# A change to a kernel

A Trainium2 kernel in raw Bass. Each change is traced through the code before it is run; then its result is given, and at the end why.

## The reference

~~~python
import numpy as np
import jax
import jax.numpy as jnp
def _softmax(x, axis=-1):
    return jax.nn.softmax(x, axis=axis)
def _gelu(x):
    return jax.nn.gelu(x, approximate=True)
def _silu(x):
    return jax.nn.silu(x)
def _sigmoid(x):
    return jax.nn.sigmoid(x)
def _layernorm(x, axis=-1, eps=1e-05):
    m = jnp.mean(x, axis=axis, keepdims=True)
    v = jnp.var(x, axis=axis, keepdims=True)
    return (x - m) / jnp.sqrt(v + eps)
def _scatter_add(tgt, idx, src, axis=0):
    return tgt.at[idx].add(src)
def _segment_sum(src, seg, n):
    return jax.ops.segment_sum(src, seg, n)
kernel_name = 'mk_adj_resnorm_d1_adj_r2_f619af'
def setup_inputs(seed: int=0):
    np.random.seed(seed)
    _w = jnp.asarray
    def _rec_inputs():
        import jax
        import jax.numpy as jnp
        _gk = jax.random.key(seed)
        x = -0.0002928 + 1 * jax.random.normal(jax.random.fold_in(_gk, 1), (8, 1024, 128), jnp.float32)
        _w = (1.0 + jnp.arange(1024, dtype=jnp.float32)) ** (-0.5)
        _w = _w / _w.mean()
        _pij = jnp.clip(0.015625 * _w[:, None] * _w[None, :], 0.0, 1.0)
        _a = jax.random.uniform(jax.random.fold_in(_gk, 2), (8, 1024, 1024)) < _pij
        adj = _a.astype(jnp.int32)
        return (x, adj)
    x, adj = _rec_inputs()
    def _L0_gnn_setup():
        import jax, jax.numpy as jnp
        import numpy as np
        B, N, D_IN, D_OUT, R = (8, 1024, 128, 128, 4)
        key = jax.random.key(seed)
        k1, k2, k3, k4 = jax.random.split(key, 4)
        x = jax.random.normal(k1, (B, N, D_IN), dtype=jnp.float32)
        adj = jnp.zeros((1,), dtype=jnp.float32)
        relation = jax.random.randint(k2, (B, N, N), 0, R + 1, dtype=jnp.int32)
        weight = jax.random.normal(k3, (R, D_IN, D_OUT), dtype=jnp.float32) * 0.05
        bias = jax.random.normal(k4, (D_OUT,), dtype=jnp.float32) * 0.05
        return {'x': x, 'adj': adj, 'relation': relation, 'weight': weight, 'bias': bias}
    _L0_gnn_all = _L0_gnn_setup()
    _L0_gnn_in = {k: v for k, v in _L0_gnn_all.items() if k in ('adj', 'weight', 'bias')}
    del _L0_gnn_all
    return {'x': x, 'adj': adj, 'L0_gnn_adj': _L0_gnn_in['adj'], 'L0_gnn_weight': _L0_gnn_in['weight'], 'L0_gnn_bias': _L0_gnn_in['bias']}
def reference(x, adj, L0_gnn_adj, L0_gnn_weight, L0_gnn_bias):
    import jax
    import jax.numpy as jnp
    def _L0_gnn_ref(x, adj, relation, weight, bias):
        import jax, jax.numpy as jnp
        import numpy as np
        B, N, D_IN, D_OUT, R = (8, 1024, 128, 128, 4)
        rel_ids = jnp.arange(1, weight.shape[0] + 1, dtype=relation.dtype)
        masks = (relation[None] == rel_ids[:, None, None, None]).astype(x.dtype)
        h = jnp.einsum('rbnm,bmd->rbnd', masks, x)
        y = jnp.einsum('rbnd,rdo->bno', h, weight)
        return y + bias
    x = _layernorm(x + _L0_gnn_ref(x, L0_gnn_adj, adj, L0_gnn_weight, L0_gnn_bias), axis=-1)
    return x
_drawn_inputs = setup_inputs
def setup_inputs(seed=0):
    import zlib
    import numpy as np
    out = dict(_drawn_inputs(seed))
    spreads = {}
    factors = {}
    for name, (base, spread) in spreads.items():
        noise = np.random.default_rng([zlib.crc32(name.encode()), seed]).standard_normal(out[name].shape)
        drawn = base * np.exp(spread * noise) if base else spread * noise
        out[name] = jnp.asarray(drawn.astype(out[name].dtype))
    for name, factor in factors.items():
        out[name] = (out[name] * factor).astype(out[name].dtype)
    return out
~~~

## The kernel

This version passes the check below.

~~~python
import concourse.bass as bass
from concourse import mybir
from contextlib import ExitStack
WORD = 4
CH = 4
PARTS = 3
ONE_BITS = 0x38
OTHER_BITS = 0xFFFFFFFF ^ (ONE_BITS * 0x01010101)
def relational_layer(nc, x, adj, weight, bias, out):
    fp32, bf16, fp8 = mybir.dt.float32, mybir.dt.bfloat16, mybir.dt.float8e4
    i32, u32 = mybir.dt.int32, mybir.dt.uint32
    ALU, ACT, AX = mybir.AluOpType, mybir.ActivationFunctionType, mybir.AxisListType
    B, N, D = x.shape
    R = weight.shape[0]
    P = 128
    TILES = N // P
    J = N // (WORD * P)
    O = TILES // CH
    HT = 2 * O
    UNITS = CH * B
    HALVES = 2 * B
    NADJ = 8
    NX = 5
    NMASK = 4
    NMT = 6
    NTOTAL = 3
    NBANK = 2
    NTP = 4
    NY = 2
    BANK = 512
    EPS = 1e-5
    LAST = B - 1
    x_p = x.rearrange("b (p t) d -> b p (t d)", p=P)
    out_p = out.rearrange("b (p t) d -> b p (t d)", p=P)
    adj_p = adj.rearrange("b (p c o) m -> b c p (o m)", p=P, c=CH)
    ctx = ExitStack()
    with ctx:
        def sb(name, shape, dt):
            return ctx.enter_context(nc.sbuf_tensor(name, shape, dt))
        def pb(name, shape, dt):
            return ctx.enter_context(nc.psum_tensor(name, shape, dt))
        def sem(name):
            return ctx.enter_context(nc.semaphore(name))
        adj_sb = sb("adj_sb", [P, NADJ, O * N], i32)
        mask = sb("mask", [P, NMASK, O * N], fp8)
        maskT = sb("maskT", [P, NMT, J, O, P, WORD], fp8)
        x_sb = sb("x_sb", [P, NX, TILES, D], fp32)
        x_rest = sb("x_rest", [P, 2, TILES, D], fp32)
        x_fine = sb("x_fine", [P, 2, TILES, D], bf16)
        x_bias = sb("x_bias", [P, 2, TILES, D], fp32)
        h_sb = sb("h_sb", [P, 2, HT, P], fp32)
        w_sb = sb("w_sb", [P, R, D], fp32)
        bias_sb = sb("bias_sb", [P, D], fp32)
        identity = sb("identity", [P, P], fp32)
        ones = sb("ones", [P, P], fp32)
        power = sb("power", [P, TILES], fp32)
        total = sb("total", [P, NTOTAL, TILES, D], fp32)
        stats = sb("stats", [P, 2, TILES, 6], fp32)
        mean_var = sb("mean_var", [P, 2, TILES, 2], fp32)
        var_eps = sb("var_eps", [P, 2, TILES], fp32)
        minus_mean = sb("minus_mean", [P, 2, TILES], fp32)
        scale = sb("scale", [P, 2, TILES], fp32)
        shift = sb("shift", [P, 2, TILES], fp32)
        out_sb = sb("out_sb", [P, B, TILES, D], fp32)
        h_all = out_sb[:, B - R:B]
        seen = sb("seen", [P, BANK], u32)
        above = sb("above", [P, 2], fp32)
        scratch = sb("scratch", [P, 1], fp32)
        flag = sb("flag", [1, 1], i32)
        h_ps = pb("h_ps", [P, NBANK, BANK], fp32)
        y_ps = pb("y_ps", [P, NY, HT, D], fp32)
        tp_ps = pb("tp_ps", [P, NTP, BANK], fp32)
        weights_loaded = sem("weights_loaded")
        bias_loaded = sem("bias_loaded")
        const_set = sem("const_set")
        x_loaded = [sem(f"x_loaded{s}") for s in range(NX)]
        adj_loaded = [sem(f"adj_loaded{s}") for s in range(NADJ)]
        masked = sem("masked")
        turned = sem("turned")
        evacuated = sem("evacuated")
        collected = sem("collected")
        rest_made = sem("rest_made")
        x_split = sem("x_split")
        biased = sem("biased")
        multiplied = sem("multiplied")
        h_copied = sem("h_copied")
        projected = sem("projected")
        added = sem("added")
        measured = sem("measured")
        aggregated = sem("aggregated")
        var_ready = sem("var_ready")
        negated = sem("negated")
        scaled = sem("scaled")
        shifted = sem("shifted")
        normed = sem("normed")
        act_normed = sem("act_normed")
        stored = sem("stored")
        flag_step = sem("flag_step")
        flag_counted = sem("flag_counted")
        flag_ready = sem("flag_ready")
        g_loaded = sem("g_loaded")
        g_rest_made = sem("g_rest_made")
        g_split = sem("g_split")
        g_masked = sem("g_masked")
        g_turned = sem("g_turned")
        g_evacuated = sem("g_evacuated")
        g_multiplied = sem("g_multiplied")
        g_h_copied = sem("g_h_copied")
        g_projected = sem("g_projected")
        g_added = sem("g_added")
        g_measured = sem("g_measured")
        g_aggregated = sem("g_aggregated")
        g_var_ready = sem("g_var_ready")
        g_scaled = sem("g_scaled")
        g_normed = sem("g_normed")
        g_stored = sem("g_stored")
        ALL = slice(0, TILES)
        HALF = [slice(0, HT), slice(HT, TILES)]
        QUARTER = [slice(c * O, (c + 1) * O) for c in range(CH)]
        def flat(tiles):
            return tiles.rearrange("p t d -> p (t d)")
        def upper(values):
            return values.bitcast(bf16).rearrange("p t (d two) -> p t two d", two=2)[:, :, 1, :]
        def load_adj(eng, b, ch, slot, done):
            eng.dma_start(adj_sb[:, slot], adj_p[b, ch]).then_inc(done, 16)
        def load_x(eng, b, slot, done):
            eng.dma_start(flat(x_sb[:, slot]), x_p[b]).then_inc(done, 16)
        def store(eng, b, place, tiles, done):
            eng.dma_start(out_p[b][:, tiles.start * D:tiles.stop * D], flat(out_sb[:, place, tiles])).then_inc(done, 16)
        def take_rest(eng, x_slot, slot, done):
            eng.tensor_tensor(x_rest[:, slot], x_sb[:, x_slot], upper(x_sb[:, x_slot]), ALU.subtract).then_inc(done, 1)
        def take_fine(eng, slot, done):
            eng.tensor_tensor(x_fine[:, slot], x_rest[:, slot], upper(x_rest[:, slot]), ALU.subtract).then_inc(done, 1)
        def add_bias(x_slot, slot, done):
            nc.gpsimd.tensor_tensor(x_bias[:, slot], x_sb[:, x_slot],
                                    bias_sb[:, :].unsqueeze(1).to_broadcast([P, TILES, D]), ALU.add).then_inc(done, 1)
        def convert_chunk(slot, done):
            nc.scalar.activation(mask[:, slot % NMASK], adj_sb[:, slot % NADJ], ACT.Copy, saturate=False).then_inc(done, 1)
        def turn_words(slot, bank, done):
            words = mask[:, slot].bitcast(fp32).rearrange("p (o k j) -> p o j k", o=O, j=J)
            for j in range(J):
                for o in range(O):
                    place = (j * O + o) * P
                    last = nc.tensor.transpose(tp_ps[:, bank, place:place + P], words[:, o, j], identity[:, :])
            last.then_inc(done, 1)
        def evacuate(bank, place, done):
            nc.vector.tensor_copy(maskT[:, place].rearrange("k j o p e -> k (j o p e)").bitcast(u32),
                                  tp_ps[:, bank].bitcast(u32)).then_inc(done, 1)
        def part_products(part, x_slot, slot, places, bank):
            n = (places.stop - places.start) * O * P
            for t in range(TILES):
                x_t = (upper(x_sb[:, x_slot]), upper(x_rest[:, slot]), x_fine[:, slot])[part][:, t, :]
                m_t = maskT[:, places, t // WORD, :, :, t % WORD].rearrange("k c o p -> k c (o p)")
                last = nc.tensor.matmul(h_ps[:, bank, 0:n], x_t, m_t,
                                        start=(part == 0 and t == 0), stop=(part == PARTS - 1 and t == TILES - 1))
            return last
        def project(h_of, y, relations, tiles, done, by):
            for n, s in enumerate(range(tiles.start, tiles.stop)):
                for r in range(relations):
                    last = nc.tensor.matmul(y[:, n, :], h_of(r)[:, s], w_sb[:, r, :],
                                            start=(r == 0), stop=(r == relations - 1))
            last.then_inc(done, by)
        def measure_rows(slot, place, tiles, done, by):
            for s in range(tiles.start, tiles.stop):
                last = nc.vector.bn_stats(stats[:, slot, s, :], total[:, place, s, :])
            last.then_inc(done, by)
        def aggregate_rows(slot, tiles, done, by):
            for s in range(tiles.start, tiles.stop):
                last = nc.vector.bn_aggr(mean_var[:, slot, s, :], stats[:, slot, s, :])
            last.then_inc(done, by)
        def lift_variance(slot, tiles, done, by):
            nc.vector.tensor_scalar(var_eps[:, slot, tiles], mean_var[:, slot, tiles, 1], EPS, None, ALU.add).then_inc(done, by)
        def row_scales(slot, tiles, done, by):
            nc.gpsimd.tensor_tensor(scale[:, slot, tiles], var_eps[:, slot, tiles], power[:, tiles], ALU.pow).then_inc(done, by)
        def normalize(b, slot, place, tiles, done, by):
            for s in tiles:
                last = nc.vector.tensor_scalar(out_sb[:, b, s, :], total[:, place, s, :], mean_var[:, slot, s, 0:1],
                                               scale[:, slot, s:s + 1], ALU.subtract, ALU.mult)
            last.then_inc(done, by)
        block = ctx.enter_context(nc.Block())
        @block.sync
        def _(sp):
            def load_unit(u):
                if u >= NADJ:
                    sp.wait_ge(masked, u - NADJ + 1)
                load_adj(sp, u // CH, u % CH, u % NADJ, adj_loaded[u % NADJ])
            def load_batch(b):
                if b >= NX:
                    sp.wait_ge(multiplied, CH * (b - NX + 1))
                    sp.wait_ge(biased, b - NX + 1)
                load_x(sp, b, b % NX, x_loaded[b % NX])
            load_unit(0)
            load_batch(0)
            load_unit(1)
            sp.dma_start(bias_sb[:, :], bias.unsqueeze(0).to_broadcast([P, D])).then_inc(bias_loaded, 16)
            load_unit(2)
            sp.dma_start(w_sb[:, 0, :], weight[0]).then_inc(weights_loaded, 16)
            for u in range(3, UNITS):
                load_unit(u)
                if u == 3:
                    load_batch(1)
                if u % CH == 1 and u // CH + 1 < B:
                    load_batch(u // CH + 1)
            for b in range(LAST):
                sp.wait_ge(normed, CH * (b + 1))
                sp.wait_ge(act_normed, CH * (b + 1))
                store(sp, b, b, ALL, stored)
            sp.wait_ge(normed, CH * LAST + 2)
            sp.wait_ge(act_normed, CH * LAST + 2)
            store(sp, LAST, LAST, HALF[0], stored)
            for c in range(2):
                sp.wait_ge(normed, CH * LAST + 3 + c)
                sp.wait_ge(act_normed, CH * LAST + 3 + c)
                store(sp, LAST, LAST, QUARTER[2 + c], stored)
            sp.wait_ge(flag_ready, 1)
            again = sp.value_load(flag[0:1, 0:1], min_val=0, max_val=P)
            sp.wait_ge(stored, 16 * (LAST + 3))
            with sp.If(again > 0):
                sp.dma_start(w_sb[:, 1:R, :], weight[1:R].rearrange("r d o -> d r o")).then_inc(weights_loaded, 16)
                sp.sem_inc(g_stored, 16)
                with sp.Fori(0, B) as b:
                    sp.wait_ge(g_stored, 16 * (b + 1))
                    load_x(sp, b, 0, g_loaded)
                    for ch in range(CH):
                        load_adj(sp, b, ch, ch, g_loaded)
                    sp.wait_ge(g_normed, b + 1)
                    store(sp, b, 0, ALL, g_stored)
                sp.wait_ge(g_stored, 16 * (B + 1))
            sp.end_ifs()
        @block.gpsimd
        def _(pool):
            nc.gpsimd.memset(power[:, :], -0.5).then_inc(const_set, 1)
            nc.gpsimd.memset(ones[:, :], 1.0).then_inc(const_set, 1)
            pool.wait_ge(const_set, 2)
            nc.gpsimd.affine_select(identity[:, :], ones[:, :], [[-1, P]], ALU.is_equal, 0.0, base=0,
                                    channel_multiplier=1).then_inc(const_set, 1)
            def rest(b):
                pool.wait_ge(x_loaded[b % NX], 16 * (b // NX + 1))
                if b >= 2:
                    pool.wait_ge(multiplied, CH * (b - 1))
                else:
                    pool.wait_ge(x_split, 1)
                take_rest(nc.gpsimd, b % NX, b % 2, rest_made)
            def fine(b):
                pool.wait_ge(rest_made, b + 1)
                take_fine(nc.gpsimd, b % 2, x_split)
            def bias_on(b):
                pool.wait_ge(x_loaded[b % NX], 16 * (b // NX + 1))
                if b >= 2:
                    pool.wait_ge(added, CH * (b - 1))
                add_bias(b % NX, b % 2, biased)
            def scales(b, tiles, count, by):
                pool.wait_ge(var_ready, count)
                if b >= 2:
                    pool.wait_ge(normed, CH * (b - 1))
                    pool.wait_ge(act_normed, CH * (b - 1))
                row_scales(b % 2, tiles, scaled, by)
                nc.gpsimd.tensor_scalar(minus_mean[:, b % 2, tiles], mean_var[:, b % 2, tiles, 0], -1.0, 0.0,
                                        ALU.mult, ALU.add).then_inc(negated, by)
                pool.wait_ge(scaled, count)
                pool.wait_ge(negated, count)
                nc.gpsimd.tensor_tensor(shift[:, b % 2, tiles], minus_mean[:, b % 2, tiles], scale[:, b % 2, tiles],
                                        ALU.mult).then_inc(shifted, by)
            def scales_half(hf):
                scales(hf // 2, HALF[hf % 2], 2 * (hf + 1), 2)
            pool.wait_ge(bias_loaded, 16)
            bias_on(0)
            for b in range(B):
                if b + 1 < B:
                    rest(b + 1)
                if b >= 1:
                    scales_half(2 * b - 1)
                if b + 1 < B:
                    fine(b + 1)
                    bias_on(b + 1)
                scales_half(2 * b)
            for c in range(2):
                scales(LAST, QUARTER[2 + c], 2 * (HALVES - 1) + c + 1, 1)
            pool.wait_ge(flag_ready, 1)
            again = pool.value_load(flag[0:1, 0:1], min_val=0, max_val=P)
            with pool.If(again > 0):
                with pool.Fori(0, B) as b:
                    pool.wait_ge(g_loaded, 16 * (1 + CH) * (b + 1))
                    take_rest(nc.gpsimd, 0, 0, g_rest_made)
                    add_bias(0, 0, g_split)
                    pool.wait_ge(g_rest_made, b + 1)
                    take_fine(nc.gpsimd, 0, g_split)
                    pool.wait_ge(g_var_ready, b + 1)
                    row_scales(0, ALL, g_scaled, 1)
            pool.end_ifs()
        @block.scalar
        def _(act):
            def convert(u):
                act.wait_ge(adj_loaded[u % NADJ], 16 * (u // NADJ + 1))
                if u >= NMASK:
                    act.wait_ge(turned, u - NMASK + 1)
                convert_chunk(u, masked)
            def copy_half(hf):
                act.wait_ge(multiplied, 2 * (hf + 1))
                if hf >= 2:
                    act.wait_ge(projected, 2 * (hf - 1))
                nc.scalar.copy(h_sb[:, hf % 2].rearrange("d t p -> d (t p)"), h_ps[:, hf % NBANK]).then_inc(h_copied, 2)
            def copy_quarter(hf, c):
                act.wait_ge(multiplied, 2 * hf + c + 1)
                if hf >= 2:
                    act.wait_ge(projected, 2 * (hf - 1))
                nc.scalar.copy(h_sb[:, hf % 2, QUARTER[c]].rearrange("d t p -> d (t p)"),
                               h_ps[:, (hf + c) % NBANK, 0:O * P]).then_inc(h_copied, 1)
            def finish(b, tiles, count, by):
                act.wait_ge(shifted, count)
                for s in tiles:
                    last = nc.scalar.activation(out_sb[:, b, s, :], total[:, b % NTOTAL, s, :], ACT.Identity,
                                                bias=shift[:, b % 2, s:s + 1], scale=scale[:, b % 2, s:s + 1])
                last.then_inc(act_normed, by)
            def finish_half(hf):
                finish(hf // 2, range(HT * (hf % 2) + 1, HT * (hf % 2) + HT, O), 2 * (hf + 1), 2)
            for u in range(NMASK):
                convert(u)
            for hf in range(HALVES - 1):
                if hf == 0:
                    copy_quarter(0, 0)
                    copy_quarter(0, 1)
                else:
                    copy_half(hf)
                if 2 * hf + NMASK < UNITS:
                    convert(2 * hf + NMASK)
                if hf >= 1:
                    finish_half(hf - 1)
                if 2 * hf + NMASK + 1 < UNITS:
                    convert(2 * hf + NMASK + 1)
            copy_quarter(HALVES - 1, 0)
            copy_quarter(HALVES - 1, 1)
            finish_half(HALVES - 2)
            for c in range(2):
                finish(LAST, (HT + O * c + 1,), 2 * (HALVES - 1) + c + 1, 1)
            act.wait_ge(flag_ready, 1)
            again = act.value_load(flag[0:1, 0:1], min_val=0, max_val=P)
            with act.If(again > 0):
                with act.Fori(0, B) as b:
                    with act.Fori(0, R) as r:
                        for half in range(2):
                            act.wait_ge(g_multiplied, 2 * R * b + 2 * r + half + 1)
                            nc.scalar.copy(h_all[:, r, HALF[half]].rearrange("d t p -> d (t p)"),
                                           h_ps[:, half]).then_inc(g_h_copied, 1)
            act.end_ifs()
        @block.vector
        def _(dve):
            nc.vector.memset(seen[:, :], 0).then_inc(collected, 1)
            def empty_bank(u):
                dve.wait_ge(turned, u + 1)
                if u >= NMT:
                    dve.wait_ge(multiplied, 2 * ((u - NMT) // 2 + 1))
                evacuate(u % NTP, u % NMT, evacuated)
                dve.wait_ge(collected, u + 1)
                nc.vector.tensor_tensor(seen[:, :], seen[:, :], tp_ps[:, u % NTP].bitcast(u32),
                                        ALU.bitwise_or).then_inc(collected, 1)
            def add(b, y, c_slice, hf, count, by):
                dve.wait_ge(projected, count)
                dve.wait_ge(biased, b + 1)
                if hf % 2 == 0 and b >= NTOTAL:
                    dve.wait_ge(act_normed, CH * (b - NTOTAL + 1))
                tiles = slice(HT * (hf % 2) + O * c_slice.start, HT * (hf % 2) + O * c_slice.stop)
                nc.vector.tensor_tensor(total[:, b % NTOTAL, tiles], y, x_bias[:, b % 2, tiles], ALU.add).then_inc(added, by)
            def measure(b, tiles, count, by):
                dve.wait_ge(added, count)
                measure_rows(b % 2, b % NTOTAL, tiles, measured, by)
            def variances(b, tiles, count, by):
                dve.wait_ge(measured, count)
                aggregate_rows(b % 2, tiles, aggregated, by)
                dve.wait_ge(aggregated, count)
                lift_variance(b % 2, tiles, var_ready, by)
            def finish(b, tiles, count, by):
                dve.wait_ge(scaled, count)
                normalize(b, b % 2, b % NTOTAL, tiles, normed, by)
            def add_half(hf):
                add(hf // 2, y_ps[:, hf % 2], slice(0, 2), hf, 2 * (hf + 1), 2)
            def measure_half(hf):
                if hf >= 4:
                    dve.wait_ge(shifted, 2 * (hf - 3))
                measure(hf // 2, HALF[hf % 2], 2 * (hf + 1), 2)
                variances(hf // 2, HALF[hf % 2], 2 * (hf + 1), 2)
            def finish_half(hf):
                finish(hf // 2, range(HT * (hf % 2), HT * (hf % 2) + HT, O), 2 * (hf + 1), 2)
            def measure_quarter(c):
                count = 2 * (HALVES - 1) + c + 1
                add(LAST, y_ps[:, (1 + c) % NY, 0:O], slice(c, c + 1), HALVES - 1, count, 1)
                measure(LAST, QUARTER[2 + c], count, 1)
                variances(LAST, QUARTER[2 + c], count, 1)
            def finish_quarter(c):
                finish(LAST, (HT + O * c,), 2 * (HALVES - 1) + c + 1, 1)
            def find_others():
                dve.wait_ge(collected, UNITS + 1)
                nc.vector.tensor_scalar(seen[:, :], seen[:, :], OTHER_BITS, None, ALU.bitwise_and).then_inc(flag_step, 1)
                dve.wait_ge(flag_step, 1)
                nc.vector.reduce_max(above[:, 0:1], seen[:, :], AX.X).then_inc(flag_step, 1)
                dve.wait_ge(flag_step, 2)
                nc.vector.tensor_scalar(above[:, 1:2], above[:, 0:1], 0.0, None, ALU.is_gt).then_inc(flag_step, 1)
            dve.wait_ge(x_loaded[0], 16)
            take_rest(nc.vector, 0, 0, rest_made)
            dve.wait_ge(rest_made, 1)
            take_fine(nc.vector, 0, x_split)
            empty_bank(0)
            empty_bank(1)
            for hf in range(HALVES - 1):
                empty_bank(2 * hf + 2)
                if hf >= 1:
                    add_half(hf - 1)
                empty_bank(2 * hf + 3)
                if hf >= 1:
                    measure_half(hf - 1)
                if hf >= 2:
                    finish_half(hf - 2)
            finish_half(HALVES - 3)
            add_half(HALVES - 2)
            measure_half(HALVES - 2)
            find_others()
            finish_half(HALVES - 2)
            measure_quarter(0)
            finish_quarter(0)
            measure_quarter(1)
            finish_quarter(1)
            dve.wait_ge(flag_counted, 1)
            nc.vector.tensor_copy(flag[:, :], tp_ps[0:1, 0, 0:1]).then_inc(flag_ready, 1)
            dve.wait_ge(flag_ready, 1)
            again = dve.value_load(flag[0:1, 0:1], min_val=0, max_val=P)
            with dve.If(again > 0):
                with dve.Fori(0, B) as b:
                    dve.wait_ge(g_loaded, 16 * (1 + CH) * (b + 1))
                    nc.vector.memset(scratch[:, :], 0.0)
                    for r in range(R):
                        for ch in range(CH):
                            k = CH * R * b + CH * r + ch
                            if r > 0:
                                dve.wait_ge(g_turned, k - NMASK + 1)
                                nc.vector.memset(scratch[:, :], 0.0)
                            nc.vector.tensor_scalar(mask[:, ch], adj_sb[:, ch], float(r + 1), None, ALU.is_equal,
                                                    saturate=False).then_inc(g_masked, 1)
                            dve.wait_ge(g_turned, k + 1)
                            if r > 0:
                                dve.wait_ge(g_multiplied, 2 * R * b + 2 * r + ch // 2 - 1)
                            evacuate(ch, ch, g_evacuated)
                    dve.wait_ge(g_projected, 2 * (b + 1))
                    dve.wait_ge(g_split, 2 * (b + 1))
                    for half in range(2):
                        last = nc.vector.tensor_tensor(total[:, 0, HALF[half]], y_ps[:, half], x_bias[:, 0, HALF[half]], ALU.add)
                    last.then_inc(g_added, 1)
                    dve.wait_ge(g_added, b + 1)
                    measure_rows(0, 0, ALL, g_measured, 1)
                    dve.wait_ge(g_measured, b + 1)
                    nc.vector.memset(scratch[:, :], 0.0)
                    aggregate_rows(0, ALL, g_aggregated, 1)
                    dve.wait_ge(g_aggregated, b + 1)
                    lift_variance(0, ALL, g_var_ready, 1)
                    dve.wait_ge(g_scaled, b + 1)
                    normalize(0, 0, 0, range(TILES), g_normed, 1)
            dve.end_ifs()
        @block.tensor
        def _(pe):
            def x_ready(part, b):
                if part == 0:
                    pe.wait_ge(x_loaded[b % NX], 16 * (b // NX + 1))
                elif part == 1:
                    pe.wait_ge(rest_made, b + 1)
                else:
                    pe.wait_ge(x_split, b + 1)
            def turn(u):
                pe.wait_ge(masked, u + 1)
                if u >= NTP:
                    pe.wait_ge(evacuated, u - NTP + 1)
                    pe.wait_ge(collected, u - NTP + 2)
                turn_words(u % NMASK, u % NTP, turned)
            def project_half(hf):
                pe.wait_ge(h_copied, 2 * (hf + 1))
                if hf >= 2:
                    pe.wait_ge(added, 2 * (hf - 1))
                project(lambda r: h_sb[:, hf % 2], y_ps[:, hf % 2], 1, HALF[0], projected, 2)
            def project_quarter(hf, c):
                pe.wait_ge(h_copied, 2 * hf + c + 1)
                pe.wait_ge(added, 2 * (hf - 1 + c))
                project(lambda r: h_sb[:, hf % 2], y_ps[:, (1 + c) % NY], 1, QUARTER[c], projected, 1)
            def products_half(hf):
                b = hf // 2
                place = 2 * hf % NMT
                pe.wait_ge(evacuated, 2 * hf + 2)
                if hf >= 2:
                    pe.wait_ge(h_copied, 2 * (hf - 1))
                for part in range(PARTS):
                    if hf % 2 == 0:
                        x_ready(part, b)
                    last = part_products(part, b % NX, b % 2, slice(place, place + 2), hf % NBANK)
                    if part == 0:
                        turn(2 * hf + 2)
                    if part == 1:
                        project_half(hf - 1)
                        turn(2 * hf + 3)
                last.then_inc(multiplied, 2)
            def products_quarter(hf, c):
                b = hf // 2
                place = (2 * hf + c) % NMT
                pe.wait_ge(evacuated, 2 * hf + c + 1)
                for part in range(PARTS):
                    if hf % 2 == 0 and c == 0:
                        x_ready(part, b)
                    last = part_products(part, b % NX, b % 2, slice(place, place + 1), (hf + c) % NBANK)
                last.then_inc(multiplied, 1)
            pe.wait_ge(const_set, 3)
            turn(0)
            products_quarter(0, 0)
            turn(1)
            products_quarter(0, 1)
            turn(2)
            turn(3)
            pe.wait_ge(weights_loaded, 16)
            pe.wait_ge(h_copied, 2)
            for hf in range(1, HALVES - 1):
                products_half(hf)
            pe.wait_ge(h_copied, 2 * (HALVES - 2))
            products_quarter(HALVES - 1, 0)
            project_half(HALVES - 2)
            pe.wait_ge(h_copied, 2 * (HALVES - 1))
            project_quarter(HALVES - 1, 0)
            products_quarter(HALVES - 1, 1)
            pe.wait_ge(flag_step, 3)
            nc.tensor.matmul(tp_ps[0:1, 0, 0:1], above[:, 1:2], ones[:, 0:1], start=True, stop=True).then_inc(flag_counted, 1)
            project_quarter(HALVES - 1, 1)
            pe.wait_ge(flag_ready, 1)
            again = pe.value_load(flag[0:1, 0:1], min_val=0, max_val=P)
            with pe.If(again > 0):
                pe.wait_ge(weights_loaded, 32)
                with pe.Fori(0, B) as b:
                    with pe.Fori(0, R) as r:
                        for half in range(2):
                            for ch in (2 * half, 2 * half + 1):
                                pe.wait_ge(g_masked, CH * R * b + CH * r + ch + 1)
                                turn_words(ch, ch, g_turned)
                            pe.wait_ge(g_split, 2 * (b + 1))
                            nc.tensor.matmul(h_ps[:, half, 0:1], x_fine[:, 0, 0, :], x_fine[:, 0, 0, 0:1],
                                             start=True, stop=True)
                            pe.wait_ge(g_evacuated, CH * R * b + CH * r + 2 * half + 2)
                            nc.tensor.matmul(h_ps[:, half, 0:1], x_fine[:, 0, 0, :], x_fine[:, 0, 0, 0:1],
                                             start=True, stop=True)
                            for part in range(PARTS):
                                last = part_products(part, 0, 0, slice(2 * half, 2 * half + 2), half)
                            last.then_inc(g_multiplied, 1)
                            pe.wait_ge(g_h_copied, 2 * R * b + 2 * r + half + 1)
                            pe.wait_ge(flag_ready, 1)
                    for half in range(2):
                        project(lambda r: h_all[:, r], y_ps[:, half], R, HALF[half], g_projected, 1)
            pe.end_ifs()
_INS = ['x', 'adj', 'L0_gnn_weight', 'L0_gnn_bias']
def kernel(**inputs):
    import numpy as _np
    import concourse.bacc as _bacc
    from concourse import mybir as _mybir
    from concourse.bass_utils import run_bass_kernel_spmd as _run
    nc = _bacc.Bacc("TRN2", target_bir_lowering=False, num_devices=1)
    arrays, args = {}, []
    for name in _INS:
        a = _np.ascontiguousarray(inputs[name])
        arrays[f"in_{name}_dram"] = a
        args.append(nc.dram_tensor(f"in_{name}_dram", a.shape, _mybir.dt.from_np(a.dtype), kind="ExternalInput").ap())
    x = inputs['x']
    out = nc.dram_tensor("out_0_dram", x.shape, _mybir.dt.from_np(_np.dtype(x.dtype)), kind="ExternalOutput").ap()
    relational_layer(nc, *args, out)
    r = _run(nc, [arrays], core_ids=[0])
    return r.results[0]["out_0_dram"]
~~~

## The check

Each version is built for the chip and then run in the instruction-level simulator with its race detector on. The run must end, and the outputs must be finite and agree with the reference within bounds. A version can fail by a data race, a semaphore race, a deadlock, NaN or inf, wrong values, a read of memory that it has not written, or a refusal by the build. The simulator fills memory that was never written with NaN and refuses most reads of bytes that still belong to an earlier tile.

## Change 1, to the kernel above

~~~diff
--- before.py
+++ after.py
@@ -24,8 +24,8 @@
     NMASK = 4
     NMT = 6
     NTOTAL = 3
-    NBANK = 2
-    NTP = 4
+    NBANK = 3
+    NTP = 3
     NY = 2
     BANK = 512
     EPS = 1e-5
@@ -74,6 +74,11 @@
         bias_loaded = sem("bias_loaded")
         const_set = sem("const_set")
         x_loaded = [sem(f"x_loaded{s}") for s in range(NX)]
+        first_loaded = [sem(f"first_loaded{o}") for o in range(O)]
+        first_masked = sem("first_masked")
+        first_turned = sem("first_turned")
+        first_evacuated = sem("first_evacuated")
+        first_collected = sem("first_collected")
         adj_loaded = [sem(f"adj_loaded{s}") for s in range(NADJ)]
         masked = sem("masked")
         turned = sem("turned")
@@ -136,16 +141,19 @@
                                     bias_sb[:, :].unsqueeze(1).to_broadcast([P, TILES, D]), ALU.add).then_inc(done, 1)
         def convert_chunk(slot, done):
             nc.scalar.activation(mask[:, slot % NMASK], adj_sb[:, slot % NADJ], ACT.Copy, saturate=False).then_inc(done, 1)
-        def turn_words(slot, bank, done):
+        def turn_words(slot, bank, tiles, done):
             words = mask[:, slot].bitcast(fp32).rearrange("p (o k j) -> p o j k", o=O, j=J)
             for j in range(J):
-                for o in range(O):
+                for o in tiles:
                     place = (j * O + o) * P
                     last = nc.tensor.transpose(tp_ps[:, bank, place:place + P], words[:, o, j], identity[:, :])
             last.then_inc(done, 1)
         def evacuate(bank, place, done):
             nc.vector.tensor_copy(maskT[:, place].rearrange("k j o p e -> k (j o p e)").bitcast(u32),
                                   tp_ps[:, bank].bitcast(u32)).then_inc(done, 1)
+        def evacuate_tile(bank, place, o, done):
+            nc.vector.tensor_copy(maskT[:, place, :, o].rearrange("k j p e -> k j (p e)").bitcast(u32),
+                                  tp_ps[:, bank].bitcast(u32).rearrange("k (j o p) -> k j o p", j=J, o=O)[:, :, o]).then_inc(done, 1)
         def part_products(part, x_slot, slot, places, bank):
             n = (places.stop - places.start) * O * P
             for t in range(TILES):
@@ -177,6 +185,10 @@
                 last = nc.vector.tensor_scalar(out_sb[:, b, s, :], total[:, place, s, :], mean_var[:, slot, s, 0:1],
                                                scale[:, slot, s:s + 1], ALU.subtract, ALU.mult)
             last.then_inc(done, by)
+        def bank_of(hf, c=0):
+            return (hf + 2 if hf > 1 else 2 * hf) % NBANK if c == 0 else (bank_of(hf) + c) % NBANK
+        def tp_bank(u, o=0):
+            return (u + 1) % NTP if u > 0 else o
         block = ctx.enter_context(nc.Block())
         @block.sync
         def _(sp):
@@ -189,17 +201,14 @@
                     sp.wait_ge(multiplied, CH * (b - NX + 1))
                     sp.wait_ge(biased, b - NX + 1)
                 load_x(sp, b, b % NX, x_loaded[b % NX])
-            load_unit(0)
+            for o in range(O):
+                sp.dma_start(adj_sb[:, 0, o * N:(o + 1) * N], adj_p[0, 0][:, o * N:(o + 1) * N]).then_inc(first_loaded[o], 16)
             load_batch(0)
-            load_unit(1)
-            sp.dma_start(bias_sb[:, :], bias.unsqueeze(0).to_broadcast([P, D])).then_inc(bias_loaded, 16)
-            load_unit(2)
-            sp.dma_start(w_sb[:, 0, :], weight[0]).then_inc(weights_loaded, 16)
-            for u in range(3, UNITS):
+            for u in range(1, UNITS):
                 load_unit(u)
                 if u == 3:
                     load_batch(1)
-                if u % CH == 1 and u // CH + 1 < B:
+                if u > 1 and u % CH == 1 and u // CH + 1 < B:
                     load_batch(u // CH + 1)
             for b in range(LAST):
                 sp.wait_ge(normed, CH * (b + 1))
@@ -210,7 +219,7 @@
             store(sp, LAST, LAST, HALF[0], stored)
             for c in range(2):
                 sp.wait_ge(normed, CH * LAST + 3 + c)
-                sp.wait_ge(act_normed, CH * LAST + 3 + c)
+                sp.wait_ge(act_normed, CH * LAST + 3)
                 store(sp, LAST, LAST, QUARTER[2 + c], stored)
             sp.wait_ge(flag_ready, 1)
             again = sp.value_load(flag[0:1, 0:1], min_val=0, max_val=P)
@@ -254,9 +263,9 @@
                 if b >= 2:
                     pool.wait_ge(normed, CH * (b - 1))
                     pool.wait_ge(act_normed, CH * (b - 1))
-                row_scales(b % 2, tiles, scaled, by)
                 nc.gpsimd.tensor_scalar(minus_mean[:, b % 2, tiles], mean_var[:, b % 2, tiles, 0], -1.0, 0.0,
                                         ALU.mult, ALU.add).then_inc(negated, by)
+                row_scales(b % 2, tiles, scaled, by)
                 pool.wait_ge(scaled, count)
                 pool.wait_ge(negated, count)
                 nc.gpsimd.tensor_tensor(shift[:, b % 2, tiles], minus_mean[:, b % 2, tiles], scale[:, b % 2, tiles],
@@ -274,8 +283,9 @@
                     fine(b + 1)
                     bias_on(b + 1)
                 scales_half(2 * b)
-            for c in range(2):
-                scales(LAST, QUARTER[2 + c], 2 * (HALVES - 1) + c + 1, 1)
+            scales(LAST, QUARTER[2], 2 * (HALVES - 1) + 1, 1)
+            pool.wait_ge(var_ready, 2 * HALVES)
+            row_scales(LAST % 2, QUARTER[3], scaled, 1)
             pool.wait_ge(flag_ready, 1)
             again = pool.value_load(flag[0:1, 0:1], min_val=0, max_val=P)
             with pool.If(again > 0):
@@ -291,7 +301,7 @@
         @block.scalar
         def _(act):
             def convert(u):
-                act.wait_ge(adj_loaded[u % NADJ], 16 * (u // NADJ + 1))
+                act.wait_ge(adj_loaded[u % NADJ], 16 * (u // NADJ + (1 if u % NADJ else 0)))
                 if u >= NMASK:
                     act.wait_ge(turned, u - NMASK + 1)
                 convert_chunk(u, masked)
@@ -299,13 +309,13 @@
                 act.wait_ge(multiplied, 2 * (hf + 1))
                 if hf >= 2:
                     act.wait_ge(projected, 2 * (hf - 1))
-                nc.scalar.copy(h_sb[:, hf % 2].rearrange("d t p -> d (t p)"), h_ps[:, hf % NBANK]).then_inc(h_copied, 2)
+                nc.scalar.copy(h_sb[:, hf % 2].rearrange("d t p -> d (t p)"), h_ps[:, bank_of(hf)]).then_inc(h_copied, 2)
             def copy_quarter(hf, c):
                 act.wait_ge(multiplied, 2 * hf + c + 1)
                 if hf >= 2:
                     act.wait_ge(projected, 2 * (hf - 1))
                 nc.scalar.copy(h_sb[:, hf % 2, QUARTER[c]].rearrange("d t p -> d (t p)"),
-                               h_ps[:, (hf + c) % NBANK, 0:O * P]).then_inc(h_copied, 1)
+                               h_ps[:, bank_of(hf, c), 0:O * P]).then_inc(h_copied, 1)
             def finish(b, tiles, count, by):
                 act.wait_ge(shifted, count)
                 for s in tiles:
@@ -314,25 +324,36 @@
                 last.then_inc(act_normed, by)
             def finish_half(hf):
                 finish(hf // 2, range(HT * (hf % 2) + 1, HT * (hf % 2) + HT, O), 2 * (hf + 1), 2)
-            for u in range(NMASK):
-                convert(u)
-            for hf in range(HALVES - 1):
-                if hf == 0:
-                    copy_quarter(0, 0)
-                    copy_quarter(0, 1)
-                else:
-                    copy_half(hf)
-                if 2 * hf + NMASK < UNITS:
-                    convert(2 * hf + NMASK)
-                if hf >= 1:
-                    finish_half(hf - 1)
-                if 2 * hf + NMASK + 1 < UNITS:
-                    convert(2 * hf + NMASK + 1)
+            act.dma_start(bias_sb[:, :], bias.unsqueeze(0).to_broadcast([P, D])).then_inc(bias_loaded, 16)
+            act.dma_start(w_sb[:, 0, :], weight[0]).then_inc(weights_loaded, 16)
+            for o in range(O):
+                act.wait_ge(first_loaded[o], 16)
+                nc.scalar.activation(mask[:, 0, o * N:(o + 1) * N], adj_sb[:, 0, o * N:(o + 1) * N],
+                                     ACT.Copy, saturate=False).then_inc(masked if o == O - 1 else first_masked, 1)
+            convert(1)
+            convert(2)
+            copy_quarter(0, 0)
+            convert(3)
+            copy_quarter(0, 1)
+            convert(4)
+            convert(5)
+            copy_quarter(1, 0)
+            copy_quarter(1, 1)
+            convert(6)
+            convert(7)
+            finish_half(0)
+            convert(8)
+            for hf in range(2, HALVES - 1):
+                copy_half(hf)
+                if 2 * hf + 5 < UNITS:
+                    convert(2 * hf + 5)
+                finish_half(hf - 1)
+                if 2 * hf + 6 < UNITS:
+                    convert(2 * hf + 6)
             copy_quarter(HALVES - 1, 0)
             copy_quarter(HALVES - 1, 1)
             finish_half(HALVES - 2)
-            for c in range(2):
-                finish(LAST, (HT + O * c + 1,), 2 * (HALVES - 1) + c + 1, 1)
+            finish(LAST, (HT + 1,), 2 * (HALVES - 1) + 1, 1)
             act.wait_ge(flag_ready, 1)
             again = act.value_load(flag[0:1, 0:1], min_val=0, max_val=P)
             with act.If(again > 0):
@@ -346,14 +367,21 @@
         @block.vector
         def _(dve):
             nc.vector.memset(seen[:, :], 0).then_inc(collected, 1)
+            def collect(u):
+                dve.wait_ge(collected, u + 1)
+                nc.vector.tensor_tensor(seen[:, :], seen[:, :], tp_ps[:, tp_bank(u)].bitcast(u32),
+                                        ALU.bitwise_or).then_inc(collected, 1)
+            def collect_first(o, done):
+                words = seen[:, :].rearrange("k (j o p) -> k j o p", j=J, o=O)[:, :, o]
+                nc.vector.tensor_tensor(words, words,
+                                        tp_ps[:, o].bitcast(u32).rearrange("k (j o p) -> k j o p", j=J, o=O)[:, :, o],
+                                        ALU.bitwise_or).then_inc(done, 1)
             def empty_bank(u):
                 dve.wait_ge(turned, u + 1)
                 if u >= NMT:
                     dve.wait_ge(multiplied, 2 * ((u - NMT) // 2 + 1))
-                evacuate(u % NTP, u % NMT, evacuated)
-                dve.wait_ge(collected, u + 1)
-                nc.vector.tensor_tensor(seen[:, :], seen[:, :], tp_ps[:, u % NTP].bitcast(u32),
-                                        ALU.bitwise_or).then_inc(collected, 1)
+                evacuate(tp_bank(u), u % NMT, evacuated)
+                collect(u)
             def add(b, y, c_slice, hf, count, by):
                 dve.wait_ge(projected, count)
                 dve.wait_ge(biased, b + 1)
@@ -381,13 +409,14 @@
                 variances(hf // 2, HALF[hf % 2], 2 * (hf + 1), 2)
             def finish_half(hf):
                 finish(hf // 2, range(HT * (hf % 2), HT * (hf % 2) + HT, O), 2 * (hf + 1), 2)
+            def add_quarter(c):
+                add(LAST, y_ps[:, (1 + c) % NY, 0:O], slice(c, c + 1), HALVES - 1, 2 * (HALVES - 1) + c + 1, 1)
             def measure_quarter(c):
                 count = 2 * (HALVES - 1) + c + 1
-                add(LAST, y_ps[:, (1 + c) % NY, 0:O], slice(c, c + 1), HALVES - 1, count, 1)
                 measure(LAST, QUARTER[2 + c], count, 1)
                 variances(LAST, QUARTER[2 + c], count, 1)
-            def finish_quarter(c):
-                finish(LAST, (HT + O * c,), 2 * (HALVES - 1) + c + 1, 1)
+            def finish_quarter(c, tiles):
+                finish(LAST, tiles, 2 * (HALVES - 1) + c + 1, 1)
             def find_others():
                 dve.wait_ge(collected, UNITS + 1)
                 nc.vector.tensor_scalar(seen[:, :], seen[:, :], OTHER_BITS, None, ALU.bitwise_and).then_inc(flag_step, 1)
@@ -397,9 +426,17 @@
                 nc.vector.tensor_scalar(above[:, 1:2], above[:, 0:1], 0.0, None, ALU.is_gt).then_inc(flag_step, 1)
             dve.wait_ge(x_loaded[0], 16)
             take_rest(nc.vector, 0, 0, rest_made)
+            for o in range(O):
+                if o == 0:
+                    dve.wait_ge(first_turned, 1)
+                else:
+                    dve.wait_ge(turned, 1)
+                evacuate_tile(o, 0, o, first_evacuated if o < O - 1 else evacuated)
             dve.wait_ge(rest_made, 1)
             take_fine(nc.vector, 0, x_split)
-            empty_bank(0)
+            dve.wait_ge(collected, 1)
+            collect_first(0, first_collected)
+            collect_first(1, collected)
             empty_bank(1)
             for hf in range(HALVES - 1):
                 empty_bank(2 * hf + 2)
@@ -410,15 +447,17 @@
                     measure_half(hf - 1)
                 if hf >= 2:
                     finish_half(hf - 2)
+            find_others()
             finish_half(HALVES - 3)
             add_half(HALVES - 2)
             measure_half(HALVES - 2)
-            find_others()
+            add_quarter(0)
+            measure_quarter(0)
             finish_half(HALVES - 2)
-            measure_quarter(0)
-            finish_quarter(0)
+            add_quarter(1)
             measure_quarter(1)
-            finish_quarter(1)
+            finish_quarter(0, (HT,))
+            finish_quarter(1, (HT + O, HT + O + 1))
             dve.wait_ge(flag_counted, 1)
             nc.vector.tensor_copy(flag[:, :], tp_ps[0:1, 0, 0:1]).then_inc(flag_ready, 1)
             dve.wait_ge(flag_ready, 1)
@@ -438,7 +477,7 @@
                             dve.wait_ge(g_turned, k + 1)
                             if r > 0:
                                 dve.wait_ge(g_multiplied, 2 * R * b + 2 * r + ch // 2 - 1)
-                            evacuate(ch, ch, g_evacuated)
+                            evacuate(ch % NTP, ch, g_evacuated)
                     dve.wait_ge(g_projected, 2 * (b + 1))
                     dve.wait_ge(g_split, 2 * (b + 1))
                     for half in range(2):
@@ -465,10 +504,10 @@
                     pe.wait_ge(x_split, b + 1)
             def turn(u):
                 pe.wait_ge(masked, u + 1)
-                if u >= NTP:
-                    pe.wait_ge(evacuated, u - NTP + 1)
-                    pe.wait_ge(collected, u - NTP + 2)
-                turn_words(u % NMASK, u % NTP, turned)
+                if u >= 2:
+                    pe.wait_ge(evacuated, max(1, u - NTP + 1))
+                    pe.wait_ge(collected, max(1, u - NTP + 1) + 1)
+                turn_words(u % NMASK, tp_bank(u), range(O), turned)
             def project_half(hf):
                 pe.wait_ge(h_copied, 2 * (hf + 1))
                 if hf >= 2:
@@ -482,12 +521,10 @@
                 b = hf // 2
                 place = 2 * hf % NMT
                 pe.wait_ge(evacuated, 2 * hf + 2)
-                if hf >= 2:
-                    pe.wait_ge(h_copied, 2 * (hf - 1))
                 for part in range(PARTS):
                     if hf % 2 == 0:
                         x_ready(part, b)
-                    last = part_products(part, b % NX, b % 2, slice(place, place + 2), hf % NBANK)
+                    last = part_products(part, b % NX, b % 2, slice(place, place + 2), bank_of(hf))
                     if part == 0:
                         turn(2 * hf + 2)
                     if part == 1:
@@ -501,23 +538,28 @@
                 for part in range(PARTS):
                     if hf % 2 == 0 and c == 0:
                         x_ready(part, b)
-                    last = part_products(part, b % NX, b % 2, slice(place, place + 1), (hf + c) % NBANK)
+                    last = part_products(part, b % NX, b % 2, slice(place, place + 1), bank_of(hf, c))
                 last.then_inc(multiplied, 1)
             pe.wait_ge(const_set, 3)
-            turn(0)
+            pe.wait_ge(first_masked, 1)
+            turn_words(0, 0, (0,), first_turned)
+            pe.wait_ge(masked, 1)
+            turn_words(0, 1, (1,), turned)
             products_quarter(0, 0)
             turn(1)
             products_quarter(0, 1)
             turn(2)
+            products_quarter(1, 0)
             turn(3)
             pe.wait_ge(weights_loaded, 16)
-            pe.wait_ge(h_copied, 2)
-            for hf in range(1, HALVES - 1):
+            project_half(0)
+            products_quarter(1, 1)
+            turn(4)
+            turn(5)
+            for hf in range(2, HALVES - 1):
                 products_half(hf)
-            pe.wait_ge(h_copied, 2 * (HALVES - 2))
             products_quarter(HALVES - 1, 0)
             project_half(HALVES - 2)
-            pe.wait_ge(h_copied, 2 * (HALVES - 1))
             project_quarter(HALVES - 1, 0)
             products_quarter(HALVES - 1, 1)
             pe.wait_ge(flag_step, 3)
@@ -532,7 +574,7 @@
                         for half in range(2):
                             for ch in (2 * half, 2 * half + 1):
                                 pe.wait_ge(g_masked, CH * R * b + CH * r + ch + 1)
-                                turn_words(ch, ch, g_turned)
+                                turn_words(ch, ch % NTP, range(O), g_turned)
                             pe.wait_ge(g_split, 2 * (b + 1))
                             nc.tensor.matmul(h_ps[:, half, 0:1], x_fine[:, 0, 0, :], x_fine[:, 0, 0, 0:1],
                                              start=True, stop=True)
~~~

### Trace

1. The hunks in order.
- NBANK 2→3 and NTP 4→3: h_ps 3 banks, tp_ps 3 banks.
- New semaphores first_loaded[2], first_masked, first_turned, first_evacuated, first_collected.
- turn_words takes a tile list; evacuate_tile is new; bank_of and tp_bank map the banks.
- SP: unit 0 loads as two DMAs; bias and w_sb loads leave SP; the last store waits act_normed at CH*LAST+3 for both quarters.
- Pool: minus_mean comes before row_scales; the last quarter gets only row_scales.
- ACT: bias/weight DMAs, split convert of unit 0, unrolled start, one last finish.
- DVE: collect, collect_first, split first evacuation, reordered tail.
- PE: split first turn, half 1 as quarters, dropped h_copied waits.
- Fallback: ch % NTP.

2. Space. Banks: h_ps 3, y_ps 2·4·128 fp32 = 2, tp_ps 3, together 8. The Trainium skill's PSUM page gives 8 banks of 2 KiB, so it fits exactly. SBUF is unchanged.

3. Is every h_ps bank copied out before reuse? bank_of gives: (0,0)→0, (0,1)→1, (1,0)→2, (1,1)→0, half 2→1, 3→2, 4→0, …, 14→16%3=1, (15,0)→2, (15,1)→0. Before (1,1), project_half(0) waits `h_copied, 2*(hf+1)` = 2, so both quarters of half 0 have left banks 0 and 1. Half 2 (bank 1) falls under the same wait. Half 3 (bank 2) follows project_half(1), h_copied ≥ 4. In general, products_half(hf) follows project_half(hf-2), h_copied ≥ 2(hf-1), which covers halves 0..hf-2; the bank's last user is hf-3. (15,0) reuses half 12's bank with h_copied ≥ 28; (15,1) reuses half 13's with ≥ 31. The removed waits are thus implied. ACT reads with the same bank_of.

4. tp_ps. Unit 0 uses banks 0 and 1, unit 1 bank 2, unit 2 bank 0, unit 3 bank 1, unit 4 bank 2. turn(2) and turn(3) wait evacuated ≥ 1 and collected ≥ 2. collected is 1 from the memset and 2 from `collect_first(1, collected)`. Tile 0's evacuation and collection count on other semaphores; does evacuated=1 cover them? The evacuation is, being earlier on the same DVE queue; the collection is not, but it is earlier than `collect_first(1, collected)`, so collected ≥ 2 covers it. The Trainium skill calls the queue strict FIFO for ScalarE/VectorE, and the increment fires on completion of the later instruction. turn(4) waits evacuated 2, collected 3: unit 1 is out of bank 2. turn(31) waits 29 and 30: units 0..28, whose last is bank 2, the bank of (31+1)%3=2. Consistent.

5. Are unwritten PSUM halves read? turn_words(0,0,(0,)) writes places 0 and 256 of bank 0; turn_words(0,1,(1,)) writes 128 and 384 of bank 1. evacuate_tile reads `[:, :, o]` of (j o p): for o=0, 0..127 and 256..383; for o=1, 128..255 and 384..511. collect_first uses the same index. Only written columns are read. The mask words for o=0 are bytes 0..1023, exactly what the first ACT piece wrote before first_masked. The maskT target is j-stride 1024 bytes with 512 contiguous bytes each, 128 u32 against 128 read per j. Shapes agree.

6. Is `seen` ordered? collect_first waits collected ≥ 1 for the memset; the two calls touch disjoint columns. collect(1) waits collected ≥ 2, on the second; the first completed before it in queue order, as with the `last.then_inc` groups. The final count is 1+32 = 33, matching `UNITS + 1`.

7. Slot 0 loads. adj_loaded[0] now counts only units 8, 16, 24. convert(8) waits 16*(1+0)=16, convert(16) 32, convert(24) 48. Slot 1 keeps u//8+1. load_unit(8) waits masked ≥ 1, incremented by unit 0's second piece, so both ACT reads are done. `u > 1` keeps batch 1 at u=3 and batch 2 at u=5.

8. Startup deadlock? PE products(0,0) needs evacuated 1, rest_made 1, x_split 1; DVE supplies them after first_turned and turned 1, which PE issued earlier. ACT does converts 1 and 2 before copy (0,0), so turn(1) and turn(2) have masked 2 and 3. convert(3) needs only multiplied 1 through the copy before it. convert(4) and convert(5) need turned 1 and 2. PE's project_half(0) gets h_copied 2; (1,1) needs evacuated 4 from empty_bank(3), fed by turn(3). ACT finish_half(0) needs shifted 2, hence DVE empty_bank(5), hence turn(5), masked 6: convert(5) precedes it. No cycle.

9. Middle trip, hf=6. PE turn(14) needs convert(14), issued in ACT trip 4 as 2·4+6, after finish_half(3), which needs DVE measure_half(3) in DVE trip 4 after empty_bank(11), turned by PE at hf=4. turn(15) needs convert(15) in ACT trip 5, after copy_half(5). All feeders are earlier. Last converts: trip 13 gives 31, and 32 is cut off.

10. Batch handoff: multiplied is 4 after (1,1), so rest(2) overwrites x_rest slot 0 only after batch 0's products. empty_bank(6) waits multiplied 2, freeing places 0 and 1.

11. Tail. PE: (15,0), project_half(14) at h_copied 30, project_quarter(15,0) into y bank 1 with added ≥ 28 (half 13, its previous user, added). DVE add_half(14) gets projected 30, add_quarter(0) gets 31. project_quarter(15,1) uses y bank 0 with added ≥ 30, already given. The flag matmul in tp bank 0 waits flag_step 3, after collected 33. ACT copies both quarters before finish_half(14), so projected 32 arrives. Every feeder precedes its wait.

12. Could the earlier measure_quarter(0) overwrite stats or mean_var of half 11 (slot 1) still in use? measure_half(14) only waits shifted 22, and half 11 gives 24. finish_half(13) earlier waits scaled 28, incremented by Pool after half 11's shift on its queue; half 11's rows are long read. Closed by that wait. DVE's own normalize of half 11 came in its loop.

13. Final rows. Quarter 2: DVE normalizes tile 4, ACT tile 5; quarter 3: DVE (6,7). act_normed ends at 30+1 = 31 = CH*LAST+3; normed reaches 31, 32. Quarter 3 uses mean_var and scale directly, so its missing shift has no reader. Pool's swap only reads mean_var, ready by var_ready. All tiles are written before their stores.

14. Moved DMAs: bias and w_sb[:,0] now leave the ACT queue, which is HWDGE; Pool waits bias_loaded 16 before use, PE weights_loaded 16. Fallback: ch 3 reuses bank 0 after g_evacuated counts ch 0 and 1; next r's ch 0 follows the wait for all four. adj holds 0 or 1, so the flag is 0.

15. Nothing remains open. The riskiest new access is turn(2) writing bank 0 while unit 0's tile 0 might still be read; `pe.wait_ge(collected, max(1, u - NTP + 1) + 1)` closes it, with DVE queue order. The remaining risk is the race detector's handling of tile 0's separate semaphores. The forecast is a pass.

Verdict before the run: it passes the check (chance of passing: 88 in 100).

### Result

The version passed the check. It also gave the right result on a Trainium2 chip.

## Why change 1 passed

A near version failed with a data race:

~~~text
PsumBankConflict: PSUM bank conflict (core 0): DVE READ(tp_ps) and the earlier PE WRITE(tp_ps) both use PSUM bank 5, partitions 0-31, and nothing orders them: the earlier instruction is PE instruction #4 and engine DVE is only synchronized with PE instructions through #2.
Prior Instruction I-1369 :  PE Matmult out=[dt.float32@tp_ps_set+384:[[1536, 128], [1, 128]]] in=[dt.float32@identity_set:[[128, 128], [1, 128]], dt.float32@mask_set+257:[[2048, 128], [2, 128]]] start_tensor_calc=True stop_tensor_calc=True is_transpose=True tile_size=(128, 128) tile_position=(0, 0)  update:S[turned]++1
[cut]
~~~

From that version to this one (the hunks that bear on the fault; one other is left out):

~~~diff
--- before.py
+++ after.py
@@ -187,4 +188,6 @@
         def bank_of(hf, c=0):
             return (hf + 2 if hf > 1 else 2 * hf) % NBANK if c == 0 else (bank_of(hf) + c) % NBANK
+        def tp_bank(u, o=0):
+            return (u + 1) % NTP if u > 0 else o
         block = ctx.enter_context(nc.Block())
         @block.sync
@@ -367,11 +370,16 @@
             def collect(u):
                 dve.wait_ge(collected, u + 1)
-                nc.vector.tensor_tensor(seen[:, :], seen[:, :], tp_ps[:, u % NTP].bitcast(u32),
+                nc.vector.tensor_tensor(seen[:, :], seen[:, :], tp_ps[:, tp_bank(u)].bitcast(u32),
                                         ALU.bitwise_or).then_inc(collected, 1)
+            def collect_first(o, done):
+                words = seen[:, :].rearrange("k (j o p) -> k j o p", j=J, o=O)[:, :, o]
+                nc.vector.tensor_tensor(words, words,
+                                        tp_ps[:, o].bitcast(u32).rearrange("k (j o p) -> k j o p", j=J, o=O)[:, :, o],
+                                        ALU.bitwise_or).then_inc(done, 1)
             def empty_bank(u):
                 dve.wait_ge(turned, u + 1)
                 if u >= NMT:
                     dve.wait_ge(multiplied, 2 * ((u - NMT) // 2 + 1))
-                evacuate(u % NTP, u % NMT, evacuated)
+                evacuate(tp_bank(u), u % NMT, evacuated)
                 collect(u)
             def add(b, y, c_slice, hf, count, by):
@@ -424,8 +432,10 @@
                 else:
                     dve.wait_ge(turned, 1)
-                evacuate_tile(0, 0, o, first_evacuated if o < O - 1 else evacuated)
+                evacuate_tile(o, 0, o, first_evacuated if o < O - 1 else evacuated)
             dve.wait_ge(rest_made, 1)
             take_fine(nc.vector, 0, x_split)
-            collect(0)
+            dve.wait_ge(collected, 1)
+            collect_first(0, first_collected)
+            collect_first(1, collected)
             empty_bank(1)
             for hf in range(HALVES - 1):
@@ -495,8 +505,8 @@
             def turn(u):
                 pe.wait_ge(masked, u + 1)
-                if u >= NTP:
-                    pe.wait_ge(evacuated, u - NTP + 1)
-                    pe.wait_ge(collected, u - NTP + 2)
-                turn_words(u % NMASK, u % NTP, range(O), turned)
+                if u >= 2:
+                    pe.wait_ge(evacuated, max(1, u - NTP + 1))
+                    pe.wait_ge(collected, max(1, u - NTP + 1) + 1)
+                turn_words(u % NMASK, tp_bank(u), range(O), turned)
             def project_half(hf):
                 pe.wait_ge(h_copied, 2 * (hf + 1))
@@ -535,5 +545,5 @@
             turn_words(0, 0, (0,), first_turned)
             pe.wait_ge(masked, 1)
-            turn_words(0, 0, (1,), turned)
+            turn_words(0, 1, (1,), turned)
             products_quarter(0, 0)
             turn(1)
~~~

Unit 0 is now turned and evacuated tile by tile, so PE may write tile 1 while DVE still reads tile 0. DVE's first read waits only for `first_turned`, and no wait on PE separates that read from tile 1's transposes. `turn_words(0, 1, (1,), turned)` keeps this right: tile 1 goes to tp_ps bank 1, and `evacuate_tile(o, 0, o, ...)` reads bank `o`.

The near version wrote both tiles into bank 0 with `turn_words(0, 0, (1,), turned)` and read with `evacuate_tile(0, 0, o, ...)`. With three h_ps and two y_ps banks first, tp_ps bank 0 is PSUM bank 5, the bank in the message. I-1369 writes +384, which is j=1, o=1, and increments `turned`: the fourth transpose. DVE was synchronized through #2, the two transposes of tile 0. The DVE instruction is cut; it is likely the first `evacuate_tile`.

The deciding rule is in the message and in the Trainium skill's PSUM page: two engines in one bank and quadrant at once collide, even at disjoint columns. Since unit 0 now takes two banks, `tp_bank` moves later units, and `turn` waits from `u >= 2`. The near version on a chip: not run.

The trace in hindsight. The forecast was right. Steps 4 and 5 give the deciding layout, unit 0 in banks 0 and 1, but never ask what happens if tile 1 shares tile 0's bank; step 15 names turn(2) as riskiest instead.

Step 8, "convert(3) needs only multiplied 1": it also waits `adj_loaded[3]` at 16. Step 11, "added ≥ 30, already given": no earlier PE wait gives it, as `find_others` now precedes `add_half(14)`; the printed wait orders it. Step 12, "measure_half(14) only waits shifted 22": it also waits added, measured and aggregated at 30. Step 8 also has DVE supply `rest_made` after `first_turned` and `turned` 1, but `take_rest(nc.vector, 0, 0, rest_made)` is issued before both of those waits. Step 13, "Pool's swap only reads mean_var": that holds for the `minus_mean` instruction, while `row_scales`, the other one swapped, reads `var_eps` and `power`; `var_ready` covers `var_eps` too. None alters the verdict.

The pass settles step 15's doubt about tile 0's separate semaphores in the detector. The fallback was not exercised, since the flag is 0.

To carry over. When one PSUM bank's fill is split so that another engine may read the first part early, check whether the later writes share that bank and quadrant with the read. Disjoint columns do not separate them; another bank or a wait does.
